# A change to a kernel

A Trainium2 kernel in raw Bass. Each change is traced through the code before it is run; then its result is given, and at the end why.

## The inputs

The reference program's inputs, by name, type and shape:

~~~text
x: float32 [16, 64, 256]
ctx_2048: float32 [16, 64, 256]
g_xattn: float32 [1]
g_ffn: float32 [1]
L0_xattn_gamma: float32 []
L0_ffn_w_gate: float32 [1024, 256]
L0_ffn_w_up: float32 [1024, 256]
L0_ffn_w_down: float32 [256, 1024]
L0_ffn_ln_weight: float32 [1024]
~~~

## The kernel

This version passes the check below. Parts that the changes do not touch are left out, as marked.

~~~python
import concourse.bass as bass
from concourse import mybir
from contextlib import ExitStack
F32 = mybir.dt.float32
BF16 = mybir.dt.bfloat16
ALU = mybir.AluOpType
ACT = mybir.ActivationFunctionType
AX = mybir.AxisListType
P = 128
UNITS, ROWS, COLS = 16, 64, 256
TILES, DH = 8, 8
INNER = 1024
KC, IC = COLS // P, INNER // P
PER = UNITS
TOTAL = TILES * PER
SPAN = UNITS * COLS
HALF = SPAN // 2
LN_EPS, CLIP_EPS, RMS_EPS = 1e-5, 1e-5, 1e-6
QMAX = 127.0
ROUND = 1.5 * 2.0 ** 23
TWO_ONES = 1.0 + 0x3F80 / 2.0 ** 23
KROWS = 9 * DH
PAIRS = TILES // 2 - 1
DMA = 16
STACKS = 3
VBUFS = 3
LAG = 18
PR_BUFS = 3
LATE, LATE_NORM = 4, 5
EDGES = [0, 4] + list(range(8, TOTAL - 7, 8)) + [TOTAL - 4, TOTAL]
GROUPS = list(zip(EDGES[:-1], EDGES[1:]))
GROUP_OF = [next(h for h, (lo, hi) in enumerate(GROUPS) if lo <= n < hi) for n in range(TOTAL)]
ENDS = {hi: h for h, (lo, hi) in enumerate(GROUPS)}
SUMS_AT = {"copy0": 30, "copy1": 38, "sums": 39, "tokens": 42, "invert": 44, "inv_out": 45, "inv_in": 48, "attention": 51}
NORM_AT = {"mean": 54, "var": 55, "norm": 56, "max_x": 58, "scale_x": 59, "int_x": 61, "turn_x": 63, "copy_x": 64}
FF_AT = {"gu0": 66, "tanh0": 68, "z0": 70, "gu1": 74, "tanh1": 76, "z1": 78, "square": 81, "weigh": 79, "max_y": 83,
         "scale_y": 84, "int_y": 88, "turn_h": 93, "copy_h": 94, "down": 101, "result": 103}
LATE_NORM_AT = {"mean": 54, "norm": 56, "int_x": 58, "turn_x": 60, "copy_x": 61}
LATE_FF_AT = {"gu0": 66, "gu1": 67, "tanh0": 68, "z0": 70, "tanh1": 70, "sq0": 71, "z1": 72, "sq1": 73, "rms": 75,
              "scale_y": 78, "int_y": 80, "turn_h": 86, "copy_h": 87, "down": 89, "result": 91}
STEPS = PER * TILES + 90
def due(item, n):
    for t in range(TILES):
        for table in (SUMS_AT, LATE_NORM_AT if t >= LATE_NORM else NORM_AT, LATE_FF_AT if t >= LATE else FF_AT):
            if item in table and n == PER * t + table[item]:
                return t
    return None
def place(n):
    t, k = divmod(n, PER)
    return t, k // 8, (k // 4) % 2, k % 4
def unit_of(n):
    t, r, a, g = place(n)
    return 8 * r + 2 * g + a
def ring_order():
    order = []
    for n in range(STEPS):
        if n - 1 in ENDS:
            order.append(("turn", ENDS[n - 1]))
        if 0 <= n - LAG < TOTAL:
            order.append(("score", n - LAG))
        for item in ("down", "turn_x", "turn_h"):
            t = due(item, n)
            if t is not None:
                order += [("low", t), ("high", t)] if item == "turn_h" and t >= LATE else [(item, t)]
    return order
RING = ring_order()
SLOT = {who: i for i, who in enumerate(RING)}
def high_half(ap):
    return ap.bitcast(BF16).rearrange("p (n two) -> p n two", two=2)[:, :, 1]
def build(nc, xh_d, kh_d, vt_d, gx_d, gf_d, gamma_d, wg_d, wu_d, wd_d, lnw_d, scr_q, scr_k, scr_o, scr_i, out_d):
    ctx = ExitStack()
    with ctx:
        def sb(name, shape, dt):
            return ctx.enter_context(nc.sbuf_tensor(name, shape, dt))
        def ps(name, shape, dt):
            return ctx.enter_context(nc.psum_tensor(name, shape, dt))
        def sem(name):
            return ctx.enter_context(nc.semaphore(name))
        xh = sb("xh", [P, TILES, COLS], F32)
        kh = sb("kh", [P, TILES, COLS], F32)
        qf = sb("qf", [P, TILES, COLS], F32)
        rq = sb("rq", [P, 2, COLS], F32)
        rk = sb("rk", [P, 2, COLS], F32)
        qp = sb("qp", [P, TILES, 3, COLS], BF16)
        kp = sb("kp", [P, TILES, 3, COLS], BF16)
        qs = sb("qs", [P, STACKS, SPAN], BF16)
        ks = sb("ks", [P, STACKS, SPAN], BF16)
        vt = sb("vt", [P, KC, TILES, UNITS, DH], F32)
        vw = sb("vw", [P, VBUFS, 2, KC, 8, 32], F32)
        pr = sb("pr", [P, PR_BUFS, 4, 2 * COLS], F32)
        mx = sb("mx", [P, 2, 2 * 8], F32)
        mxp = sb("mxp", [P, 2, 2, 2 * 8], BF16)
        mp = sb("mp", [2 * 2 * 8, 2, P], BF16)
        osb = sb("osb", [P, 2, 2, COLS], F32)
        num = sb("num", [P, 2, COLS], F32)
        den = sb("den", [P, 2, COLS // DH], F32)
        inv = sb("inv", [P, 2, COLS // DH], F32)
        invt = sb("invt", [P, 2, COLS], F32)
        stats = sb("stats", [P, TILES, 6], F32)
        mv = sb("mv", [P, TILES, 2], F32)
        ve = sb("ve", [P, TILES], F32)
        rs = sb("rs", [P, TILES], F32)
        mhalf = sb("mhalf", [P, TILES], F32)
        nm = sb("nm", [P, TILES], F32)
        mone = sb("mone", [P, 1], F32)
        identb = sb("identb", [P, P], BF16)
        ones = sb("ones", [P, P], F32)
        gates = sb("gates", [P, 3], F32)
        tg = sb("tg", [P, 2], F32)
        cx = sb("cx", [P, 1], F32)
        wf = sb("wf", [P, 3, 2 * INNER], F32)
        wt = sb("wt", [P, 3, 2 * INNER], BF16)
        wgt = wt[:, 0, :].rearrange("p (c n) -> p c n", c=KC)
        wut = wt[:, 1, :].rearrange("p (c n) -> p c n", c=KC)
        wdt = wt[:, 2, :].rearrange("p (c n) -> p c n", c=IC)
        z = wf[:, 0, :].rearrange("p (r n) -> p r n", r=2)
        y = wf[:, 1, :].rearrange("p (r n) -> p r n", r=2)
        th = kh[:, 0:4, :].rearrange("p (h t) n -> p h (t n)", h=2)
        wsum = sb("wsum", [P, 3], F32)
        wmean = sb("wmean", [P, 3], F32)
        winv = sb("winv", [P, 3], F32)
        wgh = sb("wgh", [P, 1], F32)
        wgu = sb("wgu", [P, 1], F32)
        cd = sb("cd", [P, 1], F32)
        lnw = sb("lnw", [P, INNER], F32)
        st2 = sb("st2", [P, TILES, 6], F32)
        mv2 = sb("mv2", [P, TILES, 2], F32)
        xn = sb("xn", [P, 2, COLS], F32)
        xi = sb("xi", [P, COLS], BF16)
        xt = sb("xt", [P, KC, P], BF16)
        sq = sb("sq", [P, INNER], BF16)
        yi = sb("yi", [P, INNER], BF16)
        ht = sb("ht", [P, IC, P], BF16)
        ot = sb("ot", [P, 2, COLS], F32)
        ve2, rs2, nm2, am, ams, asc, ghs, hsc, us2, ss, ym, vh, rh, fh, ah, rc, sh, osc = (
            sb(n, [P, TILES], F32) for n in (
                "ve2", "rs2", "nm2", "am", "ams", "asc", "ghs", "hsc", "us2", "ss", "ym", "vh", "rh", "fh", "ah",
                "rc", "sh", "osc"))
        ss2, ym2 = (sb(n, [P, TILES, 2], F32) for n in ("ss2", "ym2"))
        mb = [ps(f"mb_{n}", [P, 2 * COLS], F32) for n in range(2)]
        sr = [ps(f"sr_{n}", [P, 2 * COLS], F32) for n in range(3)]
        ob = ps("ob", [P, 2, COLS], F32)
        gb = ps("gb", [P, 512], F32)
        ub = ps("ub", [P, 512], F32)
        x_in = [sem(f"x_in{n}") for n in range(2 + PAIRS)]
        k_in = [sem(f"k_in{n}") for n in range(2 + PAIRS)]
        gate_in = sem("gate_in"); vt_in = [sem("vt_in0"), sem("vt_in1")]; lnw_in = sem("lnw_in")
        w_in = [sem(f"w_in{n}") for n in range(3)]
        pool_step = sem("pool_step"); dve_step = sem("dve_step")
        k_ones = sem("k_ones"); q_zero = sem("q_zero"); consts = sem("consts")
        q_stat = sem("q_stat"); q_mean = sem("q_mean"); q_rstd = sem("q_rstd"); q_normed = sem("q_normed")
        q1_cast = sem("q1_cast"); q1_left = sem("q1_left"); q2_cast = sem("q2_cast"); q3_done = sem("q3_done")
        k1_cast = sem("k1_cast"); k1_left = sem("k1_left"); k2_cast = sem("k2_cast"); k3_done = sem("k3_done")
        q_out = [sem(f"q_out{n}") for n in range(TILES)]
        k_out = [sem(f"k_out{n}") for n in range(TILES)]
        early_in = sem("early_in")
        stack_in = [sem(f"stack_in{n}") for n in range(STACKS)]
        shift_in = [sem(f"shift_in{n}") for n in range(2)]
        max_scored = sem("max_scored"); max_taken = sem("max_taken")
        max_high = sem("max_high"); max_split = sem("max_split"); max_turned = sem("max_turned"); max_cast = sem("max_cast")
        scored = sem("scored"); exp_done = sem("exp_done"); v_filled = sem("v_filled")
        pv_done = sem("pv_done"); o_copied = sem("o_copied")
        sums_out = [sem(f"sums_out{n}") for n in range(2)]
        num_in = [sem(f"num_in{n}") for n in range(2)]; den_in = [sem(f"den_in{n}") for n in range(2)]
        inverted = sem("inverted")
        inv_out = [sem(f"inv_out{n}") for n in range(2)]; inv_in = [sem(f"inv_in{n}") for n in range(2)]
        att_done = sem("att_done"); finished = sem("finished")
        tanhed = sem("tanhed"); gated = sem("gated")
        w_abs = sem("w_abs"); w_summed = sem("w_summed"); w_stat = sem("w_stat")
        w_rounded = sem("w_rounded"); w_cut = sem("w_cut"); w_ready = sem("w_ready")
        a_stat = sem("a_stat"); a_mean = sem("a_mean"); a_normed = sem("a_normed"); a_max = sem("a_max")
        a_scaled = sem("a_scaled"); a_round = sem("a_round"); x_int = sem("x_int")
        a_var = sem("a_var"); a_rstd = sem("a_rstd"); a_clip = sem("a_clip"); a_scale = sem("a_scale")
        x_turned = sem("x_turned"); x_copied = sem("x_copied")
        gu_done = sem("gu_done"); tanh_done = sem("tanh_done"); z_half = sem("z_half"); z_done = sem("z_done")
        squared = sem("squared"); y_done = sem("y_done"); y_max = sem("y_max")
        y_scaled = sem("y_scaled"); y_int = sem("y_int")
        sq_half = sem("sq_half"); y_half = sem("y_half"); ym_half = sem("ym_half"); y_var = sem("y_var"); y_rstd = sem("y_rstd")
        y_step = sem("y_step"); yr_half = sem("yr_half"); yi_low = sem("yi_low"); yi_high = sem("yi_high")
        low_turned = sem("low_turned"); high_turned = sem("high_turned"); low_copied = sem("low_copied"); high_copied = sem("high_copied")
        h_turned = sem("h_turned"); h_copied = sem("h_copied"); down_done = sem("down_done")
        o_ready = sem("o_ready"); o_out = [sem("o_out0"), sem("o_out1")]
        block = ctx.enter_context(nc.Block())
        def bank(kind, at):
            return sr[SLOT[kind, at] % 3]
        def halves_of(kind, at):
            return bank(kind, at)[:, :].bitcast(BF16).rearrange("p (c n) -> p c n", n=P)
        def shifts_in(h):
            return DMA * sum(1 if hi - lo == 8 else 2 for lo, hi in GROUPS[h % 2:h + 1:2])
        def group_rows(h):
            lo, hi = GROUPS[h]
            return 2 * (hi - lo)
        @block.sync
        def _(sp):
            out_v = out_d.rearrange("(u j d) n -> j d u n", u=UNITS, j=TILES)
            def load_xk(lo, hi, at):
                cols = slice(lo * COLS, hi * COLS)
                sp.dma_start(xh[:, lo:hi, :].rearrange("p t n -> p (t n)"), xh_d[:, cols]).then_inc(x_in[at], DMA)
                sp.dma_start(kh[:, lo:hi, :].rearrange("p t n -> p (t n)"), kh_d[:, cols]).then_inc(k_in[at], DMA)
            def q_to_dram(t):
                sp.dma_start(scr_q[t].rearrange("a d u c -> (d u) a c"), qp[:, t, :, :]).then_inc(q_out[t], DMA)
            def k_to_dram(t):
                scr = scr_k[t].rearrange("a d u c -> (d u) a c")
                sp.dma_start(scr[:, 0:3, :], kp[:, t, :, :]).then_inc(k_out[t], DMA)
                sp.dma_start(scr[:, 3:5, :], kp[:, t, 0:2, :]).then_inc(k_out[t], DMA)
            def load_keys(t, lo, hi, arrived):
                for r in range(3):
                    src = scr_k[t, r:r + 3].rearrange("a d u c -> (a d) (u c)")[:, lo:hi]
                    sp.dma_start(ks[r:KROWS:3, t % STACKS, lo:hi], src).then_inc(arrived, DMA)
            def load_queries(t):
                src = scr_q[t].rearrange("a d u c -> (a d) (u c)")
                sp.dma_start(qs[0:KROWS, t % STACKS, :], bass.AP(src.tensor, src.offset, [
                    [SPAN, 3 * DH], [0, 3], [1, SPAN]])).then_inc(stack_in[t % STACKS], DMA)
            def wait_parts(t):
                sp.wait_ge(q_out[t], DMA)
                sp.wait_ge(k_out[t], 2 * DMA)
            def next_stack(t):
                buf = t % STACKS
                wait_parts(t)
                if t >= STACKS:
                    sp.wait_ge(scored, PER * (t - STACKS + 1))
                    sp.dma_start(qs[KROWS:KROWS + 2, buf, :], qs[KROWS + 2:KROWS + 4, buf, :]).then_inc(stack_in[buf], DMA)
                else:
                    sp.wait_ge(k_ones, t + 1)
                    sp.wait_ge(q_zero, t + 1)
                load_queries(t)
                load_keys(t, 0, SPAN, stack_in[buf])
            def parts_to_dram(pair):
                sp.wait_ge(k2_cast, 3 + pair)
                sp.wait_ge(k3_done, 3 + pair)
                for t in (2 + 2 * pair, 3 + 2 * pair):
                    k_to_dram(t)
                sp.wait_ge(q2_cast, 3 + pair)
                sp.wait_ge(q3_done, 3 + pair)
                for t in (2 + 2 * pair, 3 + 2 * pair):
                    q_to_dram(t)
            def shift_rows(h):
                lo, hi = GROUPS[h]
                t, r, a, _ = place(lo)
                rows = 2 * group_rows(h)
                sp.wait_ge(max_cast, h + 1)
                row = qs[KROWS:KROWS + 2, t % STACKS, r * HALF:(r + 1) * HALF]
                if hi - lo == 8:
                    sp.dma_start(row.rearrange("o (h q) -> o h q", q=P), mp[0:rows, h % 2, :]).then_inc(shift_in[h % 2], DMA)
                else:
                    row = row.rearrange("o (g k q) -> o g k q", g=4, q=P)
                    for c in range(KC):
                        sp.dma_start(row[:, :, 2 * a + c, :], mp[c:rows:2, h % 2, :]).then_inc(shift_in[h % 2], DMA)
            def sums_to_dram(t):
                sp.wait_ge(o_copied, 2 * t + 2)
                sp.dma_start(scr_o[t].rearrange("r p n -> p r n"), osb[:, t % 2, :, :]).then_inc(sums_out[t % 2], DMA)
            def sums_by_token(t):
                sp.wait_ge(sums_out[t % 2], DMA * (t // 2 + 1))
                if t >= 2:
                    sp.wait_ge(inverted, t - 1)
                    sp.wait_ge(finished, t - 1)
                src = scr_o[t]
                sp.dma_start(den[:, t % 2, :], bass.AP(src.tensor, src.offset + DH * COLS, [
                    [COLS // DH, DH], [2 * DH * COLS, UNITS], [1, COLS // DH]])).then_inc(den_in[t % 2], DMA)
                sp.dma_start(num[:, t % 2, :], bass.AP(src.tensor, src.offset, [
                    [COLS, DH], [2 * DH * COLS, UNITS], [1, COLS]])).then_inc(num_in[t % 2], DMA)
            def inv_to_dram(t):
                sp.wait_ge(inverted, t + 1)
                sp.dma_start(scr_i[t].rearrange("u d n -> d u n"), inv[:, t % 2, :]).then_inc(inv_out[t % 2], DMA)
            def inv_by_token(t):
                sp.wait_ge(inv_out[t % 2], DMA * (t // 2 + 1))
                if t >= 2:
                    sp.wait_ge(finished, t - 1)
                src = scr_i[t]
                sp.dma_start(invt[:, t % 2, :], bass.AP(src.tensor, src.offset, [
                    [0, DH], [COLS, UNITS], [1, COLS]])).then_inc(inv_in[t % 2], DMA)
            def store(t):
                sp.wait_ge(o_ready, t + 1)
                sp.dma_start(out_v[t], ot[:, t % 2, :]).then_inc(o_out[t % 2], DMA)
            def load_pair(pair):
                load_xk(2 + 2 * pair, 4 + 2 * pair, 2 + pair)
            def load_values(at, lo, hi):
                each = UNITS * DH
                sp.dma_start(vt[:, :, lo:hi, :, :].rearrange("p c j u d -> p c (j u d)"),
                             vt_d.rearrange("(c p) n -> p c n", p=P)[:, :, lo * each:hi * each]).then_inc(vt_in[at], DMA)
# ... lines 281 to 303 left out
            load_values(0, 0, 2)
            for n in range(STEPS):
                if n - 3 in ENDS:
                    shift_rows(ENDS[n - 3])
# ... lines 308 to 311 left out
                if n == 14:
                    load_values(1, 2, TILES)
                if n % PER == 3 and 2 <= n // PER + 1 < TILES:
                    next_stack(n // PER + 1)
                t = due("sums", n)
                if t is not None:
# ... lines 318 to 325 left out
                if t is not None:
                    inv_by_token(t)
                t = due("result", n - 1)
                if t is not None:
                    store(t)
# ... lines 331 to 333 left out
        def _(pool):
            steps = [0]
            def step(ins):
                steps[0] += 1
                ins.then_inc(pool_step, 1)
                pool.wait_ge(pool_step, steps[0])
            def ones_rows(buf):
                nc.gpsimd.memset(ks[64:128, buf, :].bitcast(F32), TWO_ONES).then_inc(k_ones, 1)
                pool.wait_ge(k_ones, buf + 1)
            def rstd_q(lo, hi):
                pool.wait_ge(q_mean, hi)
                step(nc.gpsimd.tensor_scalar(ve[:, lo:hi], mv[:, lo:hi, 1], LN_EPS, None, ALU.add))
                nc.gpsimd.tensor_tensor(rs[:, lo:hi], ve[:, lo:hi], mhalf[:, 0:hi - lo], ALU.pow).then_inc(q_rstd, hi - lo)
# ... lines 347 to 367 left out
            def clear_values(buf):
                step(nc.gpsimd.memset(vw[:, buf, :, :, :, :], 0.0))
                for a in range(2):
                    step(nc.gpsimd.memset(vw[:, buf, a, :, :, 16 * a + 8:16 * a + 16], 1.0))
# ... lines 372 to 387 left out
            def fill_values(t):
                for a in range(2):
                    src = vt[:, :, t, :, :].rearrange("p c (g two) d -> p c g two d", two=2)[:, :, :, a, :]
                    nc.gpsimd.tensor_scalar(vw[:, t % VBUFS, a, :, :, 16 * a:16 * a + 8], src, cx[:, :], None,
                                            ALU.mult).then_inc(v_filled, 1)
# ... lines 393 to 405 left out
            def add_attention(t):
                pool.wait_ge(inv_in[t % 2], DMA * (t // 2 + 1))
                pool.wait_ge(num_in[t % 2], DMA * (t // 2 + 1))
                nc.gpsimd.tensor_tensor(num[:, t % 2, :], num[:, t % 2, :], invt[:, t % 2, :], ALU.mult).then_inc(att_done, 1)
                pool.wait_ge(att_done, t + 1)
                nc.gpsimd.tensor_tensor(xh[:, t, :], xh[:, t, :], num[:, t % 2, :], ALU.add).then_inc(finished, 1)
            def col(v, t):
                return v[:, t:t + 1]
            def norm_x(t):
                pool.wait_ge(a_mean, t + 1)
                step(nc.gpsimd.tensor_scalar(col(ve2, t), mv2[:, t, 1:2], LN_EPS, None, ALU.add))
                step(nc.gpsimd.tensor_tensor(col(rs2, t), col(ve2, t), mhalf[:, 0:1], ALU.pow))
                step(nc.gpsimd.tensor_scalar(col(nm2, t), mv2[:, t, 0:1], -1.0, None, ALU.mult))
                nc.gpsimd.tensor_scalar(xn[:, t % 2, :], xh[:, t, :], col(nm2, t), col(rs2, t),
                                        ALU.add, ALU.mult).then_inc(a_normed, 1)
            def rstd_x(t):
                pool.wait_ge(a_var, t - LATE_NORM + 1)
                nc.gpsimd.tensor_tensor(col(rs2, t), col(ve2, t), mhalf[:, 0:1], ALU.pow).then_inc(a_rstd, 1)
            def scales_x(t):
                nc.gpsimd.tensor_scalar(col(ghs, t), col(ams, t), wgh[:, 0:1], None, ALU.mult).then_inc(a_scaled, 1)
                step(nc.gpsimd.tensor_scalar(col(hsc, t), col(ams, t), col(ams, t), wgu[:, 0:1], ALU.mult, ALU.mult))
                nc.gpsimd.tensor_scalar(col(us2, t), col(hsc, t), col(hsc, t), 1.0 / INNER, ALU.mult, ALU.mult).then_inc(a_scaled, 1)
            def scale_x(t):
                pool.wait_ge(a_max, t + 1)
                step(nc.gpsimd.tensor_scalar(col(ams, t), col(am, t), CLIP_EPS, 1.0 / QMAX, ALU.max, ALU.mult))
                step(nc.gpsimd.tensor_tensor(col(asc, t), col(ams, t), mone[:, 0:1], ALU.pow))
                pool.wait_ge(a_normed, t + 1)
                nc.gpsimd.tensor_scalar(xn[:, t % 2, :], xn[:, t % 2, :], col(asc, t), ROUND, ALU.mult, ALU.add).then_inc(a_round, 1)
                scales_x(t)
            def late_scales_x(t):
                pool.wait_ge(a_clip, t - LATE_NORM + 1)
                scales_x(t)
            def weigh(t):
                pool.wait_ge(z_done, 2 * t + 2)
                if t >= 2:
                    pool.wait_ge(y_int, t - 1)
                nc.gpsimd.tensor_tensor(y[:, t % 2, :], z[:, t % 2, :], lnw[:, :], ALU.mult).then_inc(y_done, 1)
            def scale_y(t):
                pool.wait_ge(squared, t + 1)
                pool.wait_ge(a_scaled, 2 * t + 2)
# ... lines 446 to 454 left out
            def rstd_y(t):
                pool.wait_ge(y_var, t - LATE + 1)
                nc.gpsimd.tensor_tensor(col(rh, t), col(vh, t), mhalf[:, 0:1], ALU.pow).then_inc(y_rstd, 1)
            def cut_weight(n):
                pool.wait_ge(w_rounded, n + 1)
                nc.gpsimd.tensor_scalar(wf[:, n, :], wf[:, n, :], ROUND + 1.0, ROUND - 1.0, ALU.min, ALU.max).then_inc(w_cut, 1)
                pool.wait_ge(w_cut, n + 1)
                nc.gpsimd.tensor_scalar(wt[:, n, :], wf[:, n, :], -ROUND, 1.0, ALU.add, ALU.mult).then_inc(w_ready, 1)
            for n in range(3 * PER, STEPS):
                T, p = divmod(n, PER)
                if p == 0 and T < TILES:
                    pool.wait_ge(pv_done, 8 * (T - VBUFS + 1))
# ... lines 467 to 470 left out
                t = due("attention", n)
                if t is not None and t < LATE_NORM:
                    add_attention(t)
                t = due("norm", n)
                if t is not None:
                    if t < LATE_NORM:
                        norm_x(t)
                    else:
                        rstd_x(t)
                        late_scales_x(t)
                t = due("scale_x", n)
                if t is not None:
                    scale_x(t)
                t = due("weigh", n)
                if t is not None:
                    if t == 0:
                        pool.wait_ge(lnw_in, DMA)
                    weigh(t)
                t = due("scale_y", n)
                if t is not None:
                    if t < LATE:
                        scale_y(t)
                    else:
                        rstd_y(t)
        @block.scalar
        def _(act):
            def cast(dst, src, done):
                nc.scalar.activation(dst, src, ACT.Copy).then_inc(done, 1)
# ... lines 499 to 513 left out
            def key_pair(pair, part, done):
                two = slice(2 + 2 * pair, 4 + 2 * pair)
                k = kh[:, two, :].rearrange("p t n -> p (t n)")
                cast(kp[:, two, part, :], high_half(k).rearrange("p (t n) -> p t n", n=COLS), done)
            def query_pair(pair, part, done):
                two = slice(2 + 2 * pair, 4 + 2 * pair)
                q = qf[:, two, :].rearrange("p t n -> p (t n)")
                cast(qp[:, two, part, :], high_half(q).rearrange("p (t n) -> p t n", n=COLS), done)
# ... lines 522 to 525 left out
            def load_weight(n):
                chunks = (KC, KC, IC)[n]
                act.dma_start(wf[:, n, :].rearrange("p (c n) -> p c n", c=chunks), w_v[n]).then_inc(w_in[n], DMA)
            def first_parts(pair):
                act.wait_ge(k_in[2 + pair], DMA)
                key_pair(pair, 0, k1_cast)
                act.wait_ge(q_normed, 4 + 2 * pair)
                query_pair(pair, 0, q1_cast)
            def second_parts(pair):
                act.wait_ge(k1_left, 3 + pair)
                key_pair(pair, 1, k2_cast)
                act.wait_ge(q1_left, 3 + pair)
                query_pair(pair, 1, q2_cast)
            def exp(m):
                b = m // 4
                if m % 4 == 0 and b >= PR_BUFS:
                    act.wait_ge(pv_done, 2 * (b - PR_BUFS + 1))
                act.wait_ge(scored, m + 1)
                nc.scalar.activation(pr[:, b % PR_BUFS, m % 4, :], bank("score", m)[:, :], ACT.Exp,
                                     scale=float(DH) ** -0.5).then_inc(exp_done, 1)
            def cast_maxima(h):
                rows = 2 * group_rows(h)
                act.wait_ge(max_turned, h + 1)
                if h >= 2:
                    act.wait_ge(shift_in[h % 2], shifts_in(h - 2))
                nc.scalar.activation(mp[0:rows, h % 2, :], halves_of("turn", h)[0:rows, 0, :], ACT.Copy).then_inc(max_cast, 1)
            def copy_sums(t, r):
                act.wait_ge(pv_done, 8 * t + 4 * r + 4)
                if t >= 2:
                    act.wait_ge(sums_out[t % 2], DMA * (t // 2))
                nc.scalar.activation(osb[:, t % 2, r, :], ob[:, r, :], ACT.Copy).then_inc(o_copied, 1)
            def sum_weight(n):
                act.wait_ge(w_in[n], DMA)
                nc.scalar.activation(wt[:, n, :], wf[:, n, :], ACT.Abs, accum_out=wsum[:, n:n + 1]).then_inc(w_abs, 1)
            def round_weight(n):
                act.wait_ge(w_stat, 2)
                nc.scalar.activation(wf[:, n, :], wf[:, n, :], ACT.Copy, scale=winv[:, n:n + 1], bias=ROUND).then_inc(w_rounded, 1)
            def int_x(t):
                act.wait_ge(a_round, t + 1)
                if t >= 1:
                    act.wait_ge(x_turned, t)
                nc.scalar.activation(xi[:, :], xn[:, t % 2, :], ACT.Copy, bias=-ROUND).then_inc(x_int, 1)
            def copy_xt(t):
                act.wait_ge(x_turned, t + 1)
                if t >= 1:
                    act.wait_ge(gu_done, 2 * t)
                nc.scalar.activation(xt[:, :, :], halves_of("turn_x", t)[:, 0:KC, :], ACT.Copy).then_inc(x_copied, 1)
            def tanh_gate(t, h):
                act.wait_ge(gu_done, 2 * t + h + 1)
                act.wait_ge(a_scaled, 2 * t + 1)
                if t >= 1:
                    act.wait_ge(z_done, 2 * (t - 1) + h + 1)
                gate = mb[0] if t >= LATE and h else gb
                if t == 0 and h == 0:
                    act.wait_ge(k3_done, 3)
                nc.scalar.activation(th[:, h, :], gate[:, :], ACT.Tanh, scale=ghs[:, t:t + 1]).then_inc(tanh_done, 1)
            def square_half(t, h):
                half = slice(h * 512, (h + 1) * 512)
                i = 2 * (t - LATE) + h
                act.wait_ge(z_done, 2 * t + h + 1)
                if i >= 1:
                    act.wait_ge(sq_half, i)
                else:
                    act.wait_ge(squared, LATE)
                nc.scalar.activation(sq[:, half], z[:, t % 2, half], ACT.Square, accum_out=ss2[:, t, h:h + 1]).then_inc(sq_half, 1)
            def square(t):
                act.wait_ge(z_done, 2 * t + 2)
                if t >= 1:
                    act.wait_ge(squared, t)
                nc.scalar.activation(sq[:, :], z[:, t % 2, :], ACT.Square, accum_out=ss[:, t:t + 1]).then_inc(squared, 1)
            def int_y(t):
                act.wait_ge(y_scaled, t + 1)
                if t >= 1:
                    act.wait_ge(h_turned, t)
                nc.scalar.activation(yi[:, :], y[:, t % 2, :], ACT.Copy, bias=-ROUND).then_inc(y_int, 1)
            def copy_ht(t):
                act.wait_ge(h_turned, t + 1)
                if t >= 1:
                    act.wait_ge(down_done, t)
                nc.scalar.activation(ht[:, :, :], halves_of("turn_h", t), ACT.Copy).then_inc(h_copied, 1)
            def int_low(t):
                i = t - LATE
                act.wait_ge(yr_half, 2 * i + 1)
                if i >= 1:
                    act.wait_ge(low_turned, i)
                else:
                    act.wait_ge(h_turned, LATE)
                nc.scalar.activation(yi[:, 0:512], y[:, t % 2, 0:512], ACT.Copy, bias=-ROUND).then_inc(yi_low, 1)
            def copy_low(t):
                act.wait_ge(low_turned, t - LATE + 1)
                act.wait_ge(down_done, t)
                nc.scalar.activation(ht[:, 0:IC // 2, :], halves_of("low", t)[:, 0:IC // 2, :], ACT.Copy).then_inc(low_copied, 1)
            for n in range(STEPS):
                if n - 2 in ENDS:
                    cast_maxima(ENDS[n - 2])
                t = due("copy_x", n)
                if t is not None:
                    copy_xt(t)
                t = due("copy_h", n)
                if t is not None:
                    if t < LATE:
                        copy_ht(t)
                    else:
                        copy_low(t)
                if 0 <= n - LAG < TOTAL:
                    exp(n - LAG)
                if n in (4, 11, 19):
                    first_parts((4, 11, 19).index(n))
                if n in (8, 16, 24):
                    second_parts(n // 8 - 1)
                if n in (20, 26, 32):
                    load_weight((n - 20) // 6)
                if n == 38:
                    act.dma_start(lnw[:, :], lnw_d.rearrange("(a n) -> a n", a=1).to_broadcast((P, INNER))).then_inc(lnw_in, DMA)
                if n in (40, 45, 50):
                    sum_weight((n - 40) // 5)
                if n in (53, 55, 57):
                    round_weight((n - 53) // 2)
                for r in range(2):
                    t = due(f"copy{r}", n)
                    if t is not None:
                        copy_sums(t, r)
                t = due("int_x", n)
                if t is not None:
                    int_x(t)
                for h in range(2):
                    t = due(f"tanh{h}", n)
                    if t is not None:
                        tanh_gate(t, h)
                    t = due(f"sq{h}", n)
                    if t is not None:
                        square_half(t, h)
                t = due("square", n)
                if t is not None:
                    square(t)
                t = due("int_y", n)
                if t is not None:
                    if t < LATE:
                        int_y(t)
                    else:
                        int_low(t)
        @block.vector
        def _(dve):
            def mean_q(t):
                nc.vector.bn_stats(stats[:, t, :], xh[:, t, :]).then_inc(q_stat, 1)
                dve.wait_ge(q_stat, t + 1)
                nc.vector.bn_aggr(mv[:, t, :], stats[:, t, :]).then_inc(q_mean, 1)
            def zero_rows(buf):
                nc.vector.memset(qs[64:128, buf, :].bitcast(F32), 0.0).then_inc(q_zero, 1)
            def split_q(t):
                dve.wait_ge(q_rstd, t + 1)
                nc.vector.tensor_scalar(qf[:, t, :], xh[:, t, :], mv[:, t, 0:1], rs[:, t:t + 1],
                                        ALU.subtract, ALU.mult).then_inc(q_normed, 1)
                dve.wait_ge(q_normed, t + 1)
                nc.vector.tensor_tensor(rq[:, t, :], qf[:, t, :], high_half(qf[:, t, :]), ALU.subtract).then_inc(q1_left, 1)
                dve.wait_ge(q1_left, t + 1)
                nc.vector.tensor_tensor(qp[:, t, 2, :], rq[:, t, :], high_half(rq[:, t, :]), ALU.subtract).then_inc(q3_done, 1)
            def split_k(t):
                nc.vector.tensor_tensor(rk[:, t, :], kh[:, t, :], high_half(kh[:, t, :]), ALU.subtract).then_inc(k1_left, 1)
                dve.wait_ge(k1_left, t + 1)
                nc.vector.tensor_tensor(kp[:, t, 2, :], rk[:, t, :], high_half(rk[:, t, :]), ALU.subtract).then_inc(k3_done, 1)
            zero_rows(0)
            dve.wait_ge(x_in[0], DMA)
            mean_q(0)
            dve.wait_ge(k_in[0], DMA)
            split_k(0)
            dve.wait_ge(x_in[1], DMA)
            mean_q(1)
            split_q(0)
            dve.wait_ge(k_in[1], DMA)
            split_k(1)
            split_q(1)
            zero_rows(1)
            def mean_pair(pair):
                dve.wait_ge(x_in[2 + pair], DMA)
                for t in (2 + 2 * pair, 3 + 2 * pair):
                    mean_q(t)
            mean_pair(0)
            zero_rows(2)
            def gate_values():
                dve.wait_ge(tanhed, 1)
                nc.vector.tensor_scalar(cx[:, :], tg[:, 0:1], gates[:, 2:3], None, ALU.mult).then_inc(gated, 1)
            def reduce(n):
                h = GROUP_OF[n]
                lo, hi = GROUPS[h]
                t, r, a, g = place(n)
                at = 2 * g + a if hi - lo == 8 else g
                if n == lo and h >= 2:
                    dve.wait_ge(max_split, h - 1)
                dve.wait_ge(max_scored, n + 1)
                nc.vector.tensor_reduce(mx[:, h % 2, 2 * at:2 * at + 2], mb[n % 2][:, :].rearrange("p (c n) -> p c n", c=KC),
                                        axis=AX.X, op=ALU.max, negate=True).then_inc(max_taken, 1)
            def split_maxima(h):
                rows = group_rows(h)
                dve.wait_ge(max_taken, GROUPS[h][1])
                if h >= 2:
                    dve.wait_ge(max_turned, h - 1)
                parts = mxp[:, h % 2, :, :].rearrange("p n r -> p (n r)")
                nc.vector.tensor_copy(parts[:, 0:rows], mx[:, h % 2, 0:rows]).then_inc(max_high, 1)
                dve.wait_ge(max_high, h + 1)
                nc.vector.tensor_tensor(parts[:, rows:2 * rows], mx[:, h % 2, 0:rows], parts[:, 0:rows], ALU.subtract).then_inc(max_split, 1)
            def invert(t):
                dve.wait_ge(den_in[t % 2], DMA * (t // 2 + 1))
                if t >= 2:
                    dve.wait_ge(inv_out[t % 2], DMA * (t // 2))
                nc.vector.reciprocal(inv[:, t % 2, :], den[:, t % 2, :]).then_inc(inverted, 1)
            def weigh_means():
                dve.wait_ge(w_summed, 1)
                nc.vector.tensor_scalar(wmean[:, :], ub[:, 0:3], 1.0 / (COLS * INNER), CLIP_EPS, ALU.mult, ALU.max).then_inc(w_stat, 1)
                dve.wait_ge(w_stat, 1)
                nc.vector.reciprocal(winv[:, :], wmean[:, :]).then_inc(w_stat, 1)
                nc.vector.tensor_scalar(cd[:, :], wmean[:, 2:3], tg[:, 1:2], 1.0 / QMAX, ALU.mult, ALU.mult).then_inc(w_stat, 1)
                nc.vector.tensor_scalar(wgh[:, :], wmean[:, 0:1], 0.5, None, ALU.mult).then_inc(w_stat, 1)
                nc.vector.tensor_scalar(wgu[:, :], wmean[:, 0:1], wmean[:, 1:2], 0.5, ALU.mult, ALU.mult).then_inc(w_stat, 1)
            def mean_x(t):
                dve.wait_ge(finished, t + 1)
                nc.vector.bn_stats(st2[:, t, :], xh[:, t, :]).then_inc(a_stat, 1)
            def var_x(t):
                dve.wait_ge(a_stat, t + 1)
                nc.vector.bn_aggr(mv2[:, t, :], st2[:, t, :]).then_inc(a_mean, 1)
            def max_x(t):
                dve.wait_ge(a_normed, t + 1)
                nc.vector.tensor_reduce(am[:, t:t + 1], xn[:, t % 2, :], axis=AX.X, op=ALU.max,
                                        apply_absolute_value=True).then_inc(a_max, 1)
            def late_norm(t):
                i = t - LATE_NORM
                dve.wait_ge(a_mean, t + 1)
                nc.vector.tensor_scalar(ve2[:, t:t + 1], mv2[:, t, 1:2], LN_EPS, None, ALU.add).then_inc(a_var, 1)
            def late_scale_x(t):
                i = t - LATE_NORM
                dve.wait_ge(a_rstd, i + 1)
                nc.vector.tensor_scalar(xn[:, t % 2, :], xh[:, t, :], mv2[:, t, 0:1], rs2[:, t:t + 1],
                                        ALU.subtract, ALU.mult).then_inc(a_normed, 1)
                max_x(t)
                dve.wait_ge(a_max, t + 1)
                nc.vector.tensor_scalar(ams[:, t:t + 1], am[:, t:t + 1], CLIP_EPS, 1.0 / QMAX, ALU.max, ALU.mult).then_inc(a_clip, 1)
                dve.wait_ge(a_clip, i + 1)
                nc.vector.reciprocal(asc[:, t:t + 1], ams[:, t:t + 1]).then_inc(a_scale, 1)
                dve.wait_ge(a_scale, i + 1)
                nc.vector.tensor_scalar(xn[:, t % 2, :], xn[:, t % 2, :], asc[:, t:t + 1], ROUND, ALU.mult, ALU.add).then_inc(a_round, 1)
            def late_attention(t):
                dve.wait_ge(inv_in[t % 2], DMA * (t // 2 + 1))
                dve.wait_ge(num_in[t % 2], DMA * (t // 2 + 1))
                nc.vector.tensor_tensor(num[:, t % 2, :], num[:, t % 2, :], invt[:, t % 2, :], ALU.mult).then_inc(att_done, 1)
                dve.wait_ge(att_done, t + 1)
                nc.vector.tensor_tensor(xh[:, t, :], xh[:, t, :], num[:, t % 2, :], ALU.add).then_inc(finished, 1)
            def gate_up(t, h):
                gate, up = mb if t >= LATE and h else (gb, ub)
                half = slice(h * 512, (h + 1) * 512)
                dve.wait_ge(tanh_done, 2 * t + h + 1)
                nc.vector.scalar_tensor_tensor(out=th[:, h, :], in0=th[:, h, :], scalar=1.0, in1=gate[:, :],
                                               op0=ALU.add, op1=ALU.mult).then_inc(z_half, 1)
                dve.wait_ge(z_half, 2 * t + h + 1)
                if t >= 2 and h == 0:
                    if t - 2 < LATE:
                        dve.wait_ge(squared, t - 1)
                        dve.wait_ge(y_done, t - 1)
                    else:
                        dve.wait_ge(sq_half, 2 * (t - 1 - LATE))
                        dve.wait_ge(y_half, 2 * (t - 1 - LATE))
                nc.vector.tensor_tensor(z[:, t % 2, half], up[:, :], th[:, h, :], ALU.mult).then_inc(z_done, 1)
            def late_weigh(t, h):
                half = slice(h * 512, (h + 1) * 512)
                i = 2 * (t - LATE) + h
                if i == 0:
                    dve.wait_ge(lnw_in, DMA)
                if h == 0:
                    if t - 2 < LATE:
                        dve.wait_ge(y_int, t - 1)
                    else:
                        dve.wait_ge(yi_low, t - 1 - LATE)
                        dve.wait_ge(yi_high, t - 1 - LATE)
                dve.wait_ge(z_done, 2 * t + h + 1)
                nc.vector.tensor_tensor(y[:, t % 2, half], z[:, t % 2, half], lnw[:, half], ALU.mult).then_inc(y_half, 1)
                dve.wait_ge(y_half, i + 1)
                nc.vector.tensor_reduce(ym2[:, t, h:h + 1], y[:, t % 2, half], axis=AX.X, op=ALU.max,
                                        apply_absolute_value=True).then_inc(ym_half, 1)
            steps = [LATE]
            def step(ins):
                steps[0] += 1
                ins.then_inc(y_step, 1)
                dve.wait_ge(y_step, steps[0])
            def late_rms(t):
                def col(v):
                    return v[:, t:t + 1]
                dve.wait_ge(sq_half, 2 * (t - LATE) + 2)
                dve.wait_ge(a_scaled, 2 * t + 2)
                step(nc.vector.tensor_scalar(col(ss), ss2[:, t, 0:1], ss2[:, t, 1:2], None, ALU.add))
                nc.vector.tensor_scalar(col(vh), col(ss), col(us2), RMS_EPS, ALU.mult, ALU.add).then_inc(y_var, 1)
                dve.wait_ge(ym_half, 2 * (t - LATE) + 2)
                step(nc.vector.tensor_scalar(col(ym), ym2[:, t, 0:1], ym2[:, t, 1:2], col(hsc), ALU.max, ALU.mult))
            def late_scale_y(t):
                def col(v):
                    return v[:, t:t + 1]
                i = t - LATE
                dve.wait_ge(y_rstd, i + 1)
                step(nc.vector.tensor_scalar(col(ah), col(ym), col(rh), CLIP_EPS, ALU.mult, ALU.max))
                step(nc.vector.reciprocal(col(rc), col(ah)))
                step(nc.vector.tensor_scalar(col(fh), col(rh), col(hsc), QMAX, ALU.mult, ALU.mult))
                step(nc.vector.tensor_scalar(col(sh), col(rc), col(fh), None, ALU.mult))
                for h in range(2):
                    half = slice(h * 512, (h + 1) * 512)
                    nc.vector.tensor_scalar(y[:, t % 2, half], y[:, t % 2, half], col(sh), ROUND, ALU.mult, ALU.add).then_inc(yr_half, 1)
                step(nc.vector.tensor_scalar(col(osc), col(ah), cd[:, 0:1], None, ALU.mult))
                dve.wait_ge(yr_half, 2 * i + 2)
                if i >= 1:
                    dve.wait_ge(high_turned, i)
                else:
                    dve.wait_ge(h_turned, LATE)
                nc.vector.tensor_scalar(yi[:, 512:INNER], y[:, t % 2, 512:INNER], -ROUND, None, ALU.add).then_inc(yi_high, 1)
            def copy_high(t):
                dve.wait_ge(high_turned, t - LATE + 1)
                dve.wait_ge(down_done, t)
                nc.vector.tensor_copy(ht[:, IC // 2:IC, :], halves_of("high", t)[:, 0:IC // 2, :]).then_inc(high_copied, 1)
            def max_y(t):
                dve.wait_ge(y_done, t + 1)
                nc.vector.tensor_reduce(ym[:, t:t + 1], y[:, t % 2, :], axis=AX.X, op=ALU.max,
                                        apply_absolute_value=True).then_inc(y_max, 1)
            def result(t):
                dve.wait_ge(down_done, t + 1)
                if t >= 2:
                    dve.wait_ge(o_out[t % 2], DMA * (t // 2))
                dve.wait_ge(y_step, min(t + 1, LATE) if t < LATE else LATE + 7 * (t - LATE + 1))
                nc.vector.scalar_tensor_tensor(out=ot[:, t % 2, :], in0=bank("down", t)[:, 0:COLS], scalar=osc[:, t:t + 1], in1=xh[:, t, :],
                                               op0=ALU.mult, op1=ALU.add).then_inc(o_ready, 1)
            for n in range(STEPS):
                if n < TOTAL:
                    reduce(n)
                if n in ENDS:
                    split_maxima(ENDS[n])
                if n in (6, 14):
                    mean_pair((n - 6) // 8 + 1)
                if n == 2:
                    gate_values()
                if n == 52:
                    weigh_means()
                t = due("invert", n)
                if t is not None:
                    invert(t)
                t = due("attention", n)
                if t is not None and t >= LATE_NORM:
                    late_attention(t)
                t = due("mean", n)
                if t is not None:
                    mean_x(t)
                    if t >= LATE_NORM:
                        var_x(t)
                        late_norm(t)
                t = due("var", n)
                if t is not None:
                    var_x(t)
                t = due("norm", n)
                if t is not None and t >= LATE_NORM:
                    late_scale_x(t)
                t = due("max_x", n)
                if t is not None:
                    max_x(t)
                for h in range(2):
                    t = due(f"z{h}", n)
                    if t is not None:
                        gate_up(t, h)
                        if t >= LATE:
                            late_weigh(t, h)
                t = due("max_y", n)
                if t is not None:
                    max_y(t)
                t = due("rms", n)
                if t is not None:
                    late_rms(t)
                t = due("scale_y", n)
                if t is not None and t >= LATE:
                    late_scale_y(t)
                t = due("copy_h", n)
                if t is not None and t >= LATE:
                    copy_high(t)
                t = due("result", n)
                if t is not None:
                    result(t)
        @block.tensor
        def _(pe):
            def ring_free(who):
                i = SLOT[who] - 3
                if i >= 0:
                    kind, at = RING[i]
                    if kind == "score":
                        pe.wait_ge(exp_done, at + 1)
                    elif kind == "turn":
                        pe.wait_ge(max_cast, at + 1)
                    elif kind == "turn_x":
                        pe.wait_ge(x_copied, at + 1)
                    elif kind == "turn_h":
                        pe.wait_ge(h_copied, at + 1)
                    elif kind == "low":
                        pe.wait_ge(low_copied, at - LATE + 1)
                    elif kind == "high":
                        pe.wait_ge(high_copied, at - LATE + 1)
                    else:
                        pe.wait_ge(o_ready, at + 1)
            def score_for_max(n):
                t, u = n // PER, unit_of(n)
                if n == 0:
                    pe.wait_ge(early_in, 4 * DMA)
                elif n == PER // 2 or (n % PER == 0):
                    pe.wait_ge(stack_in[t % STACKS], DMA * (4 + 5 * (t // STACKS)))
                if n >= 2:
                    pe.wait_ge(max_taken, n - 1)
                for c in range(KC):
                    at = u * COLS + c * P
                    mm = nc.tensor.matmul(mb[n % 2][:, c * COLS:(c + 1) * COLS], qs[:, t % STACKS, at:at + P],
                                          ks[:, t % STACKS, u * COLS:(u + 1) * COLS], start=True, stop=True)
                mm.then_inc(max_scored, 1)
            def turn_maxima(h):
                rows = 2 * group_rows(h)
                pe.wait_ge(max_split, h + 1)
                ring_free(("turn", h))
                parts = mxp[:, h % 2, :, :].rearrange("p n r -> p (n r)")
                nc.tensor.transpose(halves_of("turn", h)[0:rows, 0, :], parts[:, 0:rows], identb[:, :]).then_inc(max_turned, 1)
            def score(m):
                t, u, h = m // PER, unit_of(m), GROUP_OF[m]
                if m == GROUPS[h][0]:
                    pe.wait_ge(shift_in[h % 2], shifts_in(h))
                ring_free(("score", m))
                for c in range(KC):
                    at = u * COLS + c * P
                    mm = nc.tensor.matmul(bank("score", m)[:, c * COLS:(c + 1) * COLS], ks[:, t % STACKS, at:at + P],
                                          qs[:, t % STACKS, u * COLS:(u + 1) * COLS], start=True, stop=True)
                mm.then_inc(scored, 1)
            def values(b, c):
                t, r, a, _ = place(4 * b)
                pe.wait_ge(exp_done, 4 * b + 4)
                if b % 4 == 0 and c == 0:
                    pe.wait_ge(v_filled, 2 * t + 2)
                if a == 0 and c == 0:
                    pe.wait_ge(o_copied, 2 * t + r)
                for g in range(4):
                    mm = nc.tensor.matmul(ob[32 * g:32 * g + 32, r, :], vw[:, t % VBUFS, a, c, 4 * r + g, :],
                                          pr[:, b % PR_BUFS, g, c * COLS:(c + 1) * COLS],
                                          start=(a == 0 and c == 0), stop=(a == 1 and c == KC - 1))
                mm.then_inc(pv_done, 1)
            def sum_weights():
                pe.wait_ge(w_abs, 3)
                nc.tensor.matmul(ub[:, 0:3], ones[:, :], wsum[:, :], start=True, stop=True).then_inc(w_summed, 1)
            def turn_x(t):
                pe.wait_ge(x_int, t + 1)
                ring_free(("turn_x", t))
                for c in range(KC):
                    mm = nc.tensor.transpose(halves_of("turn_x", t)[:, c, :], xi[:, c * P:(c + 1) * P], identb[:, :])
                mm.then_inc(x_turned, 1)
            def gate_up(t, h):
# ... lines 975 to 990 left out
                mm.then_inc(gu_done, 1)
            def turn_h(t):
                pe.wait_ge(y_int, t + 1)
                ring_free(("turn_h", t))
                for c in range(IC):
                    mm = nc.tensor.transpose(halves_of("turn_h", t)[:, c, :], yi[:, c * P:(c + 1) * P], identb[:, :])
                mm.then_inc(h_turned, 1)
            def turn_half(t, kind, ready, done):
                first = 0 if kind == "low" else IC // 2
                pe.wait_ge(ready, t - LATE + 1)
                ring_free((kind, t))
                for c in range(IC // 2):
                    at = (first + c) * P
                    mm = nc.tensor.transpose(halves_of(kind, t)[:, c, :], yi[:, at:at + P], identb[:, :])
                mm.then_inc(done, 1)
            def down(t):
                ring_free(("down", t))
                if t == 0:
                    pe.wait_ge(w_ready, 3)
                for c in range(IC):
# ... lines 1011 to 1014 left out
                    elif t >= LATE and c == IC // 2:
                        pe.wait_ge(high_copied, t - LATE + 1)
                    mm = nc.tensor.matmul(bank("down", t)[:, 0:COLS], ht[:, c, :], wdt[:, c, :], start=(c == 0), stop=(c == IC - 1))
                mm.then_inc(down_done, 1)
            pe.wait_ge(consts, 1)
            for n in range(STEPS):
                if n < TOTAL:
                    score_for_max(n)
# ... lines 1023 to 1033 left out
                if n == 51:
                    pe.wait_ge(consts, 2)
                    sum_weights()
                t = due("down", n)
                if t is not None:
                    down(t)
                t = due("turn_x", n)
                if t is not None:
                    turn_x(t)
                t = due("turn_h", n)
                if t is not None:
                    if t < LATE:
                        turn_h(t)
                    else:
                        turn_half(t, "low", yi_low, low_turned)
# ... lines 1049 to 1053 left out
def kernel(**inputs):
# ... lines 1055 to 1058 left out
    def by_head_row(t):
        return t.reshape(UNITS, TILES, DH, COLS).transpose(2, 0, 1, 3).reshape(P, TILES * COLS)
# ... lines 1061 to 1074 left out
    args = [nc.dram_tensor(k, v.shape, mybir.dt.from_np(v.dtype), kind="ExternalInput").ap() for k, v in arrays.items()]
    scratch = [nc.dram_tensor("scr_q", (TILES, 3, DH, UNITS, COLS), BF16, kind="Internal").ap(),
               nc.dram_tensor("scr_k", (TILES, 5, DH, UNITS, COLS), BF16, kind="Internal").ap(),
               nc.dram_tensor("scr_o", (TILES, 2, P, COLS), F32, kind="Internal").ap(),
               nc.dram_tensor("scr_i", (TILES, UNITS, DH, COLS // DH), F32, kind="Internal").ap()]
    out = nc.dram_tensor("out_x", (UNITS * ROWS, COLS), F32, kind="ExternalOutput").ap()
# ... lines 1081 to 1084 left out
~~~

## The check

Each version is built for the chip and then run in the instruction-level simulator with its race detector on. The run must end, and the outputs must be finite and agree with the reference within bounds. A version can fail by a data race, a semaphore race, a deadlock, NaN or inf, wrong values, a read of memory that it has not written, or a refusal by the build. The simulator fills memory that was never written with NaN and refuses most reads of bytes that still belong to an earlier tile.

## Change 1, to the kernel above

~~~diff
--- before.py
+++ after.py
@@ -26,19 +26,19 @@
 VBUFS = 3
 LAG = 18
 PR_BUFS = 3
-LATE, LATE_NORM = 4, 5
+LATE, LATE_NORM = 1, 2
 EDGES = [0, 4] + list(range(8, TOTAL - 7, 8)) + [TOTAL - 4, TOTAL]
 GROUPS = list(zip(EDGES[:-1], EDGES[1:]))
 GROUP_OF = [next(h for h, (lo, hi) in enumerate(GROUPS) if lo <= n < hi) for n in range(TOTAL)]
 ENDS = {hi: h for h, (lo, hi) in enumerate(GROUPS)}
 SUMS_AT = {"copy0": 30, "copy1": 38, "sums": 39, "tokens": 42, "invert": 44, "inv_out": 45, "inv_in": 48, "attention": 51}
-NORM_AT = {"mean": 54, "var": 55, "norm": 56, "max_x": 58, "scale_x": 59, "int_x": 61, "turn_x": 63, "copy_x": 64}
-FF_AT = {"gu0": 66, "tanh0": 68, "z0": 70, "gu1": 74, "tanh1": 76, "z1": 78, "square": 81, "weigh": 79, "max_y": 83,
-         "scale_y": 84, "int_y": 88, "turn_h": 93, "copy_h": 94, "down": 101, "result": 103}
-LATE_NORM_AT = {"mean": 54, "norm": 56, "int_x": 58, "turn_x": 60, "copy_x": 61}
-LATE_FF_AT = {"gu0": 66, "gu1": 67, "tanh0": 68, "z0": 70, "tanh1": 70, "sq0": 71, "z1": 72, "sq1": 73, "rms": 75,
-              "scale_y": 78, "int_y": 80, "turn_h": 86, "copy_h": 87, "down": 89, "result": 91}
-STEPS = PER * TILES + 90
+NORM_AT = {"mean": 102, "var": 103, "norm": 104, "max_x": 106, "scale_x": 107, "int_x": 109, "turn_x": 111, "copy_x": 112}
+FF_AT = {"gu0": 114, "tanh0": 116, "z0": 118, "gu1": 122, "tanh1": 124, "z1": 126, "square": 129, "weigh": 127, "max_y": 131,
+         "scale_y": 132, "int_y": 136, "turn_h": 141, "copy_h": 142, "down": 149, "result": 151}
+LATE_NORM_AT = {"mean": 102, "norm": 104, "int_x": 106, "turn_x": 108, "copy_x": 109}
+LATE_FF_AT = {"gu0": 114, "gu1": 115, "tanh0": 116, "z0": 118, "tanh1": 118, "sq0": 119, "z1": 120, "sq1": 121, "rms": 123,
+              "scale_y": 126, "int_y": 128, "turn_h": 134, "copy_h": 135, "down": 137, "result": 139}
+STEPS = PER * TILES + 140
 def due(item, n):
     for t in range(TILES):
         for table in (SUMS_AT, LATE_NORM_AT if t >= LATE_NORM else NORM_AT, LATE_FF_AT if t >= LATE else FF_AT):
@@ -764,6 +764,7 @@
                 dve.wait_ge(a_scale, i + 1)
                 nc.vector.tensor_scalar(xn[:, t % 2, :], xn[:, t % 2, :], asc[:, t:t + 1], ROUND, ALU.mult, ALU.add).then_inc(a_round, 1)
             def late_attention(t):
+                dve.wait_ge(finished, t)
                 dve.wait_ge(inv_in[t % 2], DMA * (t // 2 + 1))
                 dve.wait_ge(num_in[t % 2], DMA * (t // 2 + 1))
                 nc.vector.tensor_tensor(num[:, t % 2, :], num[:, t % 2, :], invt[:, t % 2, :], ALU.mult).then_inc(att_done, 1)
~~~

### Trace

**1. The hunks.**
- `LATE, LATE_NORM = 1, 2`: tile 0 alone keeps the early feed-forward, tiles 0 and 1 the early norm. This touches `LATE`-relative counts on `y_step`, `sq_half`, `yr_half`, `yi_low`, `a_var`, `a_clip`, the gate banks `mb`, and which engine adds attention.
- The four tables move by 48; `SUMS_AT` stays. `STEPS` is 268. `RING`/`SLOT` (three `sr` banks) follow.
- `dve.wait_ge(finished, t)` opens `late_attention`, ahead of writes to `num` and `xh`.

**2. Trip numbers.** Tile 0: gu0 114, gu1 122, z1 126, weigh 127, scale_y 132, turn_h 141, down 149, result 151. Tile 1 (late FF, early norm): norm 120, turn_x 127, gu0 130, gu1 131, z0 134, rms 139, turn_h 150, down 153, result 155. Tile 2: norm 136, turn_x 140, gu0 146. Tile 7: down 249, result 251, store 252, below 268. Old tile 4 had gu1 at 64+67=131 and old tile 5 norm at 80+56=136, so the timetable is the old one with tile t playing t+3. What can differ is parity, counts, and work left in `SUMS_AT`. No item falls on the same n for two tiles (z1: 126, 136; norm: 104, 120, 136; scale_y: 132, 142), so `due` hides none.

**3. `mb` as gate banks.** Does tile 1's gu1 overwrite scores still being reduced? `score_for_max` ends at n=127 and the first use of `mb` is at 131. The wait in PE `gate_up` is partly left out; the printed distance from `TOTAL` is unchanged.

**4. Who adds attention.** Pool does tiles 0 and 1 at n=51 and 67; DVE does 2 to 7 at 83, 99, ..., 163. Can DVE's `finished` increment overtake Pool's? Tile 2 first waits `finished` 2, which needs both Pool increments; tile 3 waits 3, which DVE's own tile 2 supplies. `mean_x(1)`, at 118, comes too late to give this order, so the added line carries it. `att_done` follows: Pool waits for 2 before its tile 1 addition raises `finished` to 2, and only then can DVE make 3.

**5. Can DVE hang at n=83?** It needs `inv_in` of tile 2, sent by SP at step 80. That waits `inv_out`, issued at 77 after `inverted` 3, which DVE raised at 76. SP's intervening `shift_rows` is at 75 (end 72), fed by DVE's split at 72, PE and ACT; the next is at 83. What PE needs from DVE, `max_taken` and `max_split`, comes from reduces and splits DVE has issued. `finished` 2 comes from Pool at 67, whose weight work depends on DVE's `weigh_means` at 52. SP `tokens` of tile 4 (n=106) waits `finished` 3, DVE's at 83; tile 7 at 154 waits `finished` 6, DVE's at 131. No cycle.

**6. `xh` and `num`.** DVE now writes `xh[:, 2, :]` where Pool did. Could the early query work still read it? Part of that code (`split_pair`) is left out. But `inv_in` stands behind the sums, those behind scores, those behind `stack_in`, `q_out` and the query parts made from `q_normed`. For `num[:, 0, :]`, `tokens(2)` waits `finished` 1 before overwriting tile 0; `tokens(4)` waits 3, after DVE's last read of tile 2. Closed for both parities.

**7. `xn` and the norm handover.** Tile 2 on DVE writes `xn[:, 0, :]` at 136; ACT read it in `int_x(0)`. DVE passed `tanh_done` 1 in z0 of tile 0 at 118, which stands behind `x_int`, `x_turned`, `x_copied` and the gate matmuls. For tile 7 the write at 216 follows z0 of tile 5 at 198. `a_normed`: `max_x(1)` waits 2 before DVE raises it to 3. `a_round`: z0 of tile 1 at 134 stands behind `int_x(1)`, hence `a_round` 2. `a_var`, `a_rstd` and `a_clip` count from 1 at tile 2. `a_scaled` remains two per tile, all from Pool: tile 1's `late_rms` waits 4, supplied by `scale_x(1)` at 123.

**8. `z`, `y`, `sq`, `yi`, `ht`.** Tile 1 writes `z[:, 1, :]` unguarded; no earlier tile used it, and the weights under `wf` were cut before the matmuls (that wait is in unprinted `gate_up` lines). Tile 2 waits `squared` 1 and `y_done` 1 for tile 0. Tile 3 waits `sq_half` 2 and `y_half` 2, tile 1's halves; tile 7 waits 10, tile 5's.
`late_weigh(1,0)` waits `y_int` 0, which is empty, yet its target row is `y` row 1, fresh for tiles. Tile 2 waits `y_int` 1; tile 3 waits `yi_low` 1 and `yi_high` 1. `square_half` starts behind `squared` 1, and both `yi` writers behind `h_turned` 1. `copy_low(1)` and `copy_high(1)` wait `down_done` 1, before overwriting `ht`.

**9. `y_step`.** DVE starts at 1 and adds seven per late tile: two in `late_rms`, five in `late_scale_y`. `result(1)` waits 1+7=8, tile 7 waits 50. May DVE's first increment be mistaken for Pool's? Its wait is for 2, which needs Pool's one and its own one. `result(0)` at 151 comes after DVE has passed 8 at tile 1's `scale_y`, 142, so `osc` of tile 0 is there. Pool's side, `scale_y`, is partly left out; the wait for a full sum does not let one source replace the other.

**10. The ring.** Is a slot freed by something queued behind its own wait? Before 111 only scores and turns use it, released by ACT. Once scores end at 145, the order settles to x(t+1), low(t), high(t), down(t), four per tile on three banks. low(3) waits high_copied of tile 2; high(3) at 182 waits `o_ready` of tile 2, result at 171; down(2) waits x_copied of tile 3, at 157; x(4) at 172 waits low_copied of tile 2, at 167. Each releaser sits earlier. SLOT and the PE loop use the same order of down, turn_x, turn_h.

**11. Weighing.** Every printed count rebases with `LATE`, parity guards are even-handed, and operands keep legal engines and memories. The riskiest new access is DVE's `xh`/`num` update beside Pool's, with shared `finished`; `dve.wait_ge(finished, t)` closes it. What remains is the unprinted `gate_up`, `down` and `scale_y` lines. The forecast is that the version passes.

Verdict before the run: it passes the check (chance of passing: 85 in 100).

### Result

The version passed the check. It also gave the right result on a Trainium2 chip.

## Why change 1 passed

A near version failed with a semaphore race:

~~~text
SemaphoreRace: DVE (I-1537) increments semaphore 178:att_done from 2 to 3 and is not ordered after Pool (I-461)'s wait for it >= 2, which can be met by Pool (I-459) (incremented it to 2) and also by this update: on hardware the wait may pass after either.
~~~

From that version to this one:

~~~diff
--- before.py
+++ after.py
@@ -765,4 +765,5 @@
                 nc.vector.tensor_scalar(xn[:, t % 2, :], xn[:, t % 2, :], asc[:, t:t + 1], ROUND, ALU.mult, ALU.add).then_inc(a_round, 1)
             def late_attention(t):
+                dve.wait_ge(finished, t)
                 dve.wait_ge(inv_in[t % 2], DMA * (t // 2 + 1))
                 dve.wait_ge(num_in[t % 2], DMA * (t // 2 + 1))
~~~

The easiest place to break is where attention passes from Pool to DVE. With `LATE_NORM` at 2, Pool runs `add_attention` for tiles 0 and 1 (n = 51, 67), and DVE runs `late_attention` from tile 2 (n = 83). Both engines increment `att_done`, and Pool waits on it in between: `pool.wait_ge(att_done, t + 1)` is a wait for 2 at tile 1.

The near version lacks `dve.wait_ge(finished, t)`. The message shows DVE (I-1537) raising `att_done` from 2 to 3, unordered after Pool (I-461)'s wait for >= 2. The rule, from the message: an increment that can also meet another engine's wait must be ordered after that wait, or after the increments that the wait counts. `num_in` gives no such order, since `sums_by_token(2)` waits only `finished` 1.

The added line makes DVE wait for `finished` 2. Pool's tile 1 addition supplies that increment, and Pool issues it after its `att_done` wait. Later tiles wait on DVE's own increments.

In the passing kernel, `mean_x(4)` at n = 118 waits `finished` 5 on DVE before tile 5's attention at n = 131. Here `mean_x(1)` is also at 118, after 83, so that cover is gone. The version also ran correctly on the chip; no chip run of the near version is shown.

The trace in hindsight. The forecast was right. Step 4 decided it: Pool has to pass its tile 1 `att_done` wait before it raises `finished` to 2, and `mean_x(1)` comes too late to give the order. The near version's message confirms that reading.

Steps 3, 6, 7, 8 and 9 leaned on lines left out of `gate_up`, `split_pair` and `scale_y`. The pass settles these for the simulator: no race was reported on `mb`, `xh` or `y_step`. The correct chip run agrees for its output.

To carry over. When a constant moves the tile at which one engine takes over a shared semaphore from another, find the wait that ordered the handover before. Check by step number that it still precedes the new owner's first increment.
